# Last row tile of the output finished, evacuated and stored in two column halves held in separate PSUM banks

A Trainium2 kernel in raw Bass, reviewed for correctness before it was run.

## The reference

~~~python
import numpy as np
import jax
import jax.numpy as jnp
def _softmax(x, axis=-1):
    return jax.nn.softmax(x, axis=axis)
def _gelu(x):
    return jax.nn.gelu(x, approximate=True)
def _silu(x):
    return jax.nn.silu(x)
def _sigmoid(x):
    return jax.nn.sigmoid(x)
def _layernorm(x, axis=-1, eps=1e-05):
    m = jnp.mean(x, axis=axis, keepdims=True)
    v = jnp.var(x, axis=axis, keepdims=True)
    return (x - m) / jnp.sqrt(v + eps)
def _scatter_add(tgt, idx, src, axis=0):
    return tgt.at[idx].add(src)
def _segment_sum(src, seg, n):
    return jax.ops.segment_sum(src, seg, n)
kernel_name = 'mk_prb_d1_jaxref_r8_7a434a'
def setup_inputs(seed: int=0):
    np.random.seed(seed)
    _w = jnp.asarray
    def _L0_attn_setup():
        import jax, jax.numpy as jnp
        import numpy as np
        B, N, D = (8, 128, 512)
        H = 8
        HEAD_DIM = D // H
        E = HEAD_DIM // H
        key = jax.random.key(seed)
        ks = jax.random.split(key, 7)
        s = 0.02
        return {'x': jax.random.normal(ks[0], (B, N, D), dtype=jnp.float32), 'Wqk_w': jax.random.normal(ks[1], (2 * HEAD_DIM, D), dtype=jnp.float32) * s, 'Wqk_b': jnp.zeros((2 * HEAD_DIM,), dtype=jnp.float32), 'Wv_w': jax.random.normal(ks[2], (HEAD_DIM, D), dtype=jnp.float32) * s, 'Wv_b': jnp.zeros((HEAD_DIM,), dtype=jnp.float32), 'Wo_w': jax.random.normal(ks[3], (D, HEAD_DIM), dtype=jnp.float32) * s, 'Wo_b': jnp.zeros((D,), dtype=jnp.float32)}
    _L0_attn_in = _L0_attn_setup()
    def _L0_ffn_setup():
        import jax, jax.numpy as jnp
        import numpy as np
        TOP_K = 2
        key = jax.random.key(seed)
        k0, k1, k2 = jax.random.split(key, 3)
        B, S, D, H, E = (4, 256, 512, 512, 8)
        sc = 1.0 / np.sqrt(D).astype(np.float32)
        x = jax.random.normal(k0, (B, S, D), dtype=jnp.float32)
        W_gate = jax.random.normal(k1, (D, E), dtype=jnp.float32) * sc
        b_gate = jnp.zeros((E,), dtype=jnp.float32)
        W_e = jax.random.normal(k2, (E, D, H), dtype=jnp.float32) * sc
        b_e = jnp.zeros((E, H), dtype=jnp.float32)
        return {'x': x, 'W_gate': W_gate, 'b_gate': b_gate, 'W_e': W_e, 'b_e': b_e}
    _L0_ffn_in = _L0_ffn_setup()
    _d = {'L0_attn_x': _L0_attn_in['x'], 'L0_attn_Wqk_w': _L0_attn_in['Wqk_w'], 'L0_attn_Wqk_b': _L0_attn_in['Wqk_b'], 'L0_attn_Wv_w': _L0_attn_in['Wv_w'], 'L0_attn_Wv_b': _L0_attn_in['Wv_b'], 'L0_attn_Wo_w': _L0_attn_in['Wo_w'], 'L0_attn_Wo_b': _L0_attn_in['Wo_b'], 'L0_ffn_W_gate': _L0_ffn_in['W_gate'], 'L0_ffn_b_gate': _L0_ffn_in['b_gate'], 'L0_ffn_W_e': _L0_ffn_in['W_e'], 'L0_ffn_b_e': _L0_ffn_in['b_e']}
    _x0 = _d['L0_attn_x']
    _d['L0_attn_x'] = jax.random.normal(jax.random.fold_in(jax.random.key(seed), 1), (4, 512, 512), dtype=_x0.dtype)
    del _x0
    return _d
def reference(L0_attn_x, L0_attn_Wqk_w, L0_attn_Wqk_b, L0_attn_Wv_w, L0_attn_Wv_b, L0_attn_Wo_w, L0_attn_Wo_b, L0_ffn_W_gate, L0_ffn_b_gate, L0_ffn_W_e, L0_ffn_b_e):
    def _L0_attn_ref(x, Wqk_w, Wqk_b, Wv_w, Wv_b, Wo_w, Wo_b):
        import jax, jax.numpy as jnp
        import numpy as np
        B, N, D = (8, 128, 512)
        H = 8
        HEAD_DIM = D // H
        E = HEAD_DIM // H
        b, n, _ = x.shape
        qk = (x @ Wqk_w.T + Wqk_b).reshape(b, n, H, E, 2)
        q = jnp.transpose(qk[..., 0], (0, 2, 1, 3))
        k = jnp.transpose(qk[..., 1], (0, 2, 1, 3))
        v = (x @ Wv_w.T + Wv_b).reshape(b, n, H, E)
        v = jnp.transpose(v, (0, 2, 1, 3))
        scores = jnp.einsum('bhqd,bhkd->bhqk', q, k)
        attn = jax.nn.softmax(scores, axis=-1) / jnp.asarray(HEAD_DIM ** 0.5, x.dtype)
        out = jnp.einsum('bhsl,bhlv->bhsv', attn, v)
        out = jnp.transpose(out, (0, 2, 1, 3)).reshape(b, n, H * E)
        return out @ Wo_w.T + Wo_b
    def _L0_ffn_ref(x, W_gate, b_gate, W_e, b_e):
        import jax, jax.numpy as jnp
        import numpy as np
        TOP_K = 2
        logits = x @ W_gate + b_gate
        _, top_idx = jax.lax.top_k(logits, TOP_K)
        y_all = jax.nn.relu(jnp.einsum('bsd,edh->bseh', x, W_e) + b_e)
        y = jnp.take_along_axis(y_all, top_idx[..., None], axis=2)
        return y.mean(axis=2)
    x = L0_attn_x
    xn = _layernorm(x, axis=-1)
    x = x + _L0_attn_ref(xn, L0_attn_Wqk_w, L0_attn_Wqk_b, L0_attn_Wv_w, L0_attn_Wv_b, L0_attn_Wo_w, L0_attn_Wo_b) + _L0_ffn_ref(xn, L0_ffn_W_gate, L0_ffn_b_gate, L0_ffn_W_e, L0_ffn_b_e)
    return x
_drawn_inputs = setup_inputs
def setup_inputs(seed=0):
    import zlib
    import numpy as np
    out = dict(_drawn_inputs(seed))
    spreads = {'L0_attn_Wqk_b': (0.0, 0.8),
     'L0_attn_Wv_b': (0.0, 0.8),
     'L0_attn_Wo_b': (0.0, 0.1),
     'L0_ffn_b_gate': (0.0, 0.1),
     'L0_ffn_b_e': (0.0, 0.1)}
    factors = {'L0_attn_Wqk_w': 8.0, 'L0_attn_Wv_w': 8.0, 'L0_attn_Wo_w': 8.0}
    for name, (base, spread) in spreads.items():
        noise = np.random.default_rng([zlib.crc32(name.encode()), seed]).standard_normal(out[name].shape)
        drawn = base * np.exp(spread * noise) if base else spread * noise
        out[name] = jnp.asarray(drawn.astype(out[name].dtype))
    for name, factor in factors.items():
        out[name] = (out[name] * factor).astype(out[name].dtype)
    return out
~~~

## The kernel before

This version passed the check below.

Parts that the change does not touch are left out, as marked.

~~~python
from contextlib import ExitStack
import concourse.bass as bass
from concourse import mybir
F32 = mybir.dt.float32
F32R = mybir.dt.float32r
BF16 = mybir.dt.bfloat16
F16 = mybir.dt.float16
I32 = mybir.dt.int32
U32 = mybir.dt.uint32
ALU = mybir.AluOpType
ACT = mybir.ActivationFunctionType
AX = mybir.AxisListType
P = 128
B, N, D = 4, 512, 512
T = B * N
NT = T // P
KC = D // P
H, HE = 8, 8
HD = H * HE
G = 2
HG = H // G
NE, F = 8, 512
QT = N // P
NS = (2 * T + NE * (P - 1)) // P
NSE = NS + NS % 2
NF = 8
NC = 2 * NT
EPS = 1e-5
BY_128 = 1.5 * 2.0 ** 30
VC = HE + 1
V0 = 2 * HD
GC = V0 + H * VC
PW = GC + NE
RI = 6
RW = 5
RING = 3
GROUPS = ((0, 2), (2, 4), (4, 6), (6, 8), (8, 12), (12, 16))
RX = 14
XF = 12
LATE = 4
NW = 2 * LATE
SCALES_AT = {0: 4, 2: 5}
SPLIT_STEP = dict(zip((5, 7, 9, 11, 13, 15), range(NW - 2)))
W_STEP = {0: 0, 1: 1, 3: 2, 5: 3, 7: 4, 9: 5, 11: 6, 12: 7}
LATE_STEP = {13: (LATE,), 14: (LATE + 1,), 15: (LATE + 2, LATE + 3)}
TOPS_AT = {8: (0,), **{i: (2 * i - 17, 2 * i - 16) for i in range(9, NT)}}
AFTER = NE - 1
K_LAY, Q_LAY = (0, 1, 1, 1), (0, 2, 0, 2)
FREE_0, FREE_1 = NT, 2 * NT
SCORES_AT = 5, 21
FIRST_UNIT_AT = NS - 2
assert SCORES_AT[0] + H * QT // 2 <= SCORES_AT[1] and SCORES_AT[1] + H * QT // 2 <= FIRST_UNIT_AT
TURNED_AT = {(0, 1): ("max", 1, 1), (0, 5): ("k", 3, 0), (0, 7): ("q", 3, 0), (1, 0): ("max", 2, 0), (1, 1): ("k", 3, 1), (1, 4): ("q", 3, 1), (2, 0): ("max", 2, 1), (2, 7): ("max", 3, 0), (3, 3): ("max", 3, 1)}
OUT_AT = (("o", 1), ("turn", 3), ("out", 5), ("out", 5), ("out", 7), ("out", 7))
LAST_OUT_AT = (("o", 2), ("turn", 3), ("out", 4), ("out", 4), ("out", 6), ("out", 7))
TURNS_AT = {18: ("k", 1), 20: ("q", 1), 32: ("k", 2), 34: ("q", 2)}
SCORES_IN = (0, 0, 2, 2, 2, 2, 1, 2, 1, 2, 1, 0, 1, 1, 2, 1, 2, 0, 2, 0, 1, 2, 0, 2, 1, 1, 1, 1, 2, 0, 1, 1, 1, 2, 2, 0, 2, 1, 2, 2, 2, 1, 1, 1, 0, 2, 0, 2, 1, 2, 1, 2, 0, 0, 0, 0, 0, 0, 0, 0, 0, 0, 0, 0)
FREE_AT = {e: (2 * T + (e + 1) * (P - 1)) // P for e in (3, 4, 5)}
BY_ROWS = [(b, g) for b in range(B - 1) for g in range(G)]
def attention_and_experts(nc, x, wqk, bqk, wv, bv, wo, bo, wg, bg, we, be, out):
    x_rows = x.rearrange("b n d -> (b n) d")
    out_rows = out.rearrange("b n d -> (b n) d")
    xn_dram = nc.dram_tensor("xn_rows", (T, D), F32).ap()
    y_dram = nc.dram_tensor("expert_rows", (NS * P, F), F32).ap()
    ctx = ExitStack()
    with ctx:
        def sb(name, shape, dt, where=ctx):
            return where.enter_context(nc.sbuf_tensor(name, shape, dt))
        def sem(name):
            return ctx.enter_context(nc.semaphore(name))
# ... lines 71 to 162 left out
        ps_l = ctx.enter_context(nc.psum_tensor("ps_l", [P, 4, 512], F32))
        ps_r = ctx.enter_context(nc.psum_tensor("ps_r", [P, RING, 512], F32))
        ps_o = ctx.enter_context(nc.psum_tensor("ps_o", [P, 512], F32))
# ... lines 166 to 230 left out
        values_wide = sem("values_wide")
        o_kept = sem("o_kept")
        o_laid = sem("o_laid")
        acc_in = [sem(f"acc_in{i}") for i in range(NT)]
# ... lines 235 to 237 left out
        res_made = sem("res_made")
        last_made = sem("last_made")
        res_out = [sem(f"res_out{s}") for s in range(4)]
        def first_values(b):
            return v_first[:, b - 1] if b else v_first_0[:]
# ... lines 243 to 267 left out
            return []
        def tile_maxima(n):
            for b in range(2):
                k = n - SCORES_AT[b]
                if 0 <= k < H * QT // 2:
                    return batch_scores(b, 2 * k, 2)
            return []
        def spread_scores():
            halves = [[] for t in range(2 * 2 * HG * B)]
            left = [("score", b, g * HG + j, i) for b in range(2, B) for g in range(G) for i in range(QT) for j in range(HG)]
            for t, count in enumerate(SCORES_IN):
                for _ in range(count):
                    taken = [item[2] % HG for item in halves[t]] + [2 * (t % 2), 2 * (t % 2) + 1]
                    item = [item for item in left if item[2] % HG not in taken][0]
                    left.remove(item)
                    halves[t].append(item)
            return halves
        half_scores = spread_scores()
        TAIL = ("o", 0), ("o", 1), ("turn", 0), ("out", 0), ("turn", 1), ("out", 1), ("out", 2), ("out", 3)
        LAST = 2 * HG * B - 1
        query_halves = [slice(N // 2 * part, N // 2 * (part + 1)) for part in range(2)]
        ring = [("k", 0, 0), ("k", 0, 1), ("q", 0, 0), ("q", 0, 1)]
        for n in range(NS):
            ring += tile_scores(n) + tile_jobs(n)
        for b in range(B):
            for u in range(2 * HG):
                t = 2 * (2 * HG * b + u)
                ring += half_scores[t] + unit_jobs(b, u) + half_scores[t + 1]
        in_tiles = 4 + sum(len(tile_scores(n) + tile_jobs(n)) for n in range(NS))
        last_jobs = [job for u in range(HG, 2 * HG) for job in unit_jobs(B - 1, u)]
        in_bank = {item: n % (RING + 1) if n < in_tiles else (n - in_tiles) % RING for n, item in enumerate(ring)}
        in_bank |= {job: n % (RING - 1) for n, job in enumerate(last_jobs)}
        user_before = {item: [other for other in ring[:n] if in_bank[other] == in_bank[item]][-1:] for n, item in enumerate(ring)}
        KEPT = ("k", "q", "max", "turn", "first")
        score_no = {item: n for n, item in enumerate(item for item in ring if item[0] == "score")}
        misc_no = {item: n for n, item in enumerate(item for item in ring if item[0] != "score")}
        act_no = {item: n for n, item in enumerate(item for item in ring if item[0] in KEPT)}
        dve_no = {item: n for n, item in enumerate(item for item in ring if item[0] not in KEPT)}
        group_scores = {(b, g): [item for item in ring if item[0] == "score" and item[1] == b and item[2] // HG == g] for b in range(B) for g in range(G)}
        def ring_bank(item):
            return ps_r[:, in_bank[item], :] if in_bank[item] < RING else ps_o[:]
        def wait_kept(eng, item):
            if item[0] in KEPT:
                eng.wait_ge(freed_by_act, act_no[item] + 1)
            else:
                eng.wait_ge(freed_by_dve, dve_no[item] + 1)
        def wait_bank(eng, item):
            for other in user_before[item]:
                wait_kept(eng, other)
        def wait_moved(eng, b, g):
            eng.wait_ge(max_moved, 16 * 2 * QT * (G * b + g + 1))
        def wait_filled(eng, job):
            eng.wait_ge(misc_filled, misc_no[job] + 1)
        def wait_tail(eng, kind, part):
            eng.wait_ge(misc_filled, len(misc_no) + TAIL.index((kind, part)) + 1)
        first_half_2 = ps_r[:, in_bank[ring[0]], 0:D // 2]
        def logit_pair(half):
            return (ps_t, ps_y)[half]
        def last_sums(part):
            return (ps_o[:], ps_r[:, RING - 1, :])[part]
        def tail_bank(i):
            return (ps_l[:, 2, :], ps_r[:, 2, :], ps_o[:], ps_l[:, 3, :])[i]
        def v_columns(ap):
            return ap[:, :, V0:GC].rearrange("p c (h e) -> p c h e", e=VC)
        ramp_ps, lower_ps = ps_t[:, 0, 0:NSE], ps_t[:, 0, NE * NE:2 * NE * NE].rearrange("p (e f) -> p e f", e=NE)
        pairs_ps, tokens_ps = ps_t[:, 0, P:2 * P], ps_t[:, 0, 3 * P + 2 * NC:3 * P + 3 * NC]
        ramp_pairs = pairs_ps.bitcast(F16).rearrange("p (c k) -> p c k", k=2)
        token_pairs = tokens_ps[:, 0:NC // 2].bitcast(F16).rearrange("p (j k) -> p j k", k=2)
        place = ps_t[:, 0, 2 * P:2 * P + NT * NE].rearrange("p (i e) -> p i e", e=NE)
        slot_f = ps_t[:, 0, 3 * P:3 * P + NC].rearrange("p (r i) -> p r i", r=2)
        assert NSE <= NE * NE and 2 * NE * NE <= P and NT * NE <= P and T <= 2 ** 11 and (NT - 2) % 2 == 0
        slot_t = ps_t[:, 0, 3 * P + NC:3 * P + 2 * NC].rearrange("p (r i) -> p r i", r=2)
        wp_ps = ps_r[:, 0:2, :].rearrange("p a (c n) -> p (a c) n", c=2)[:, :, 0:3 * HD]
        def x_buf(i):
            at = i % RX
            if at < RI:
                return row_in[:, at, :]
            return w_split[:, NE - 1, (at - RI) // KC, (at - RI) % KC, :].bitcast(F32)
        def x_landed(eng, i):
            eng.wait_ge(x_in[i % RX], 16 * (i // RX + 1))
# ... lines 348 to 358 left out
        def norm_group(i):
            return [first <= i < end for first, end in GROUPS].index(True)
        def lay_out(eng, step, steps, b, which):
            s, first, hi_at, lo_at, laid = ((0, 0.0, (2, 10), 18, q_laid[b]) if which == "q" else
# ... lines 363 to 374 left out
        def _(sp):
            def load_x(i):
                if i >= RX:
                    sp.wait_ge(xn_made, i - RX + 1)
                sp.dma_start(x_buf(i), x_rows[i * P:(i + 1) * P, :]).then_inc(x_in[i % RX], 16)
            def load_w(c):
                if c >= RW:
                    sp.wait_ge(w_hi_made, c - RW + 1)
                e, half = divmod(c, 2)
                src = we[e].rearrange("(c p) h -> p c h", p=P)[:, 2 * half:2 * half + 2, :]
                sp.dma_start(w_split[:, e, 1, 2 * half:2 * half + 2, :].bitcast(F32), src).then_inc(w_in[c % RW], 16)
            def load_late(e):
                if e == NE - 1:
                    sp.wait_ge(xn_made, RX)
                sp.dma_start(w_split[:, e, 1, :, :].bitcast(F32), we[e].rearrange("(c p) h -> p c h", p=P)).then_inc(late_in[e - LATE], 16)
            for i in range(XF):
                load_x(i)
            for i in range(NT):
                sp.wait_ge(xn_made, i + 1)
                sp.dma_start(xn_dram[i * P:(i + 1) * P, :], row_mid[:, i % 4, :]).then_inc(xn_out[i % 4], 16)
                if i + XF < NT:
                    load_x(i + XF)
# ... lines 397 to 400 left out
            def load_bias_e(k):
                es = slice(NE // 2 * k, NE // 2 * (k + 1))
                sp.dma_start(bias_e[:, es, :], be[es, :].rearrange("(a e) h -> a e h", a=1).to_broadcast([P, NE // 2, F])).then_inc(bias_e_in[k], 16)
            sp.wait_ge(projected, NT)
            sp.wait_ge(proj_kept, NT)
            load_bias_e(0)
            sp.wait_ge(rows_turned, 2)
            load_bias_e(1)
            def move_max(b, g):
                if (b, g) != (0, 0):
                    sp.wait_ge(max_moved, 16 * 2 * QT * (G * b + g))
                wait_kept(sp, ("max", b, g))
                for s in range(2):
                    for i in range(QT):
                        rows = slice((s * QT + i) * HG, (s * QT + i + 1) * HG)
                        sp.dma_start(q_t[b][s:P:32, g, i * P:(i + 1) * P].bitcast(F32), max_rows[rows, g, :].bitcast(F32)).then_inc(max_moved, 16)
            def load_acc(i):
                sp.dma_start(acc[:, i, :], x_rows[i * P:(i + 1) * P, :]).then_inc(acc_in[i], 16)
            MOVES_AT = {15: (0, 0), 23: (0, 1), 31: (1, 0)}
            ACC_AT = {FREE_AT[3] - 1: range(0, 7), FREE_AT[4] - 1: range(7, 15), FREE_AT[5] - 1: range(15, NT)}
            for n in range(NS):
                sp.wait_ge(y_done, n + 1)
                sp.dma_start(y_dram[n * P:(n + 1) * P, :], row_mid[:, n % 4, :]).then_inc(y_out[n % 4], 16)
                if n in MOVES_AT:
                    move_max(*MOVES_AT[n])
                for i in ACC_AT.get(n, ()):
                    load_acc(i)
            def store(i):
                if i < NT - QT:
                    wait_kept(sp, ("out", i // QT, i % QT))
                elif i < NT - 1:
                    sp.wait_ge(res_made, i - (NT - QT) + 1)
                else:
                    sp.wait_ge(last_made, 1)
                sp.dma_start(out_rows[i * P:(i + 1) * P, :], res[:, i % 4, :]).then_inc(res_out[i % 4], 16)
            move_max(1, 1)
            move_max(2, 0)
            for i in range(NT):
                if i == QT:
                    move_max(2, 1)
                store(i)
            for s in range(4):
                sp.wait_ge(res_out[s], 16 * NT // 4)
        @block.gpsimd
        def _(pool):
            steps = [0]
            def link(ins):
                steps[0] += 1
                ins.then_inc(pool_step, 1)
                pool.wait_ge(pool_step, steps[0])
            link(pool.memset(ident[:], 0.0))
            pool.affine_select(out=ident[:], in_=ident[:], compare_op=ALU.not_equal, fill=1.0, base=0,
                               pattern=[[-1, P]], channel_multiplier=1).then_inc(consts_ready, 1)
            pool.memset(eps_t[:], EPS).then_inc(consts_ready, 1)
            link(pool.memset(ones[:], 1.0))
            pool.affine_select(out=before[:], in_=ones[:], compare_op=ALU.is_gt, fill=0.0, base=0,
                               pattern=[[1, P]], channel_multiplier=-1).then_inc(consts_ready, 1)
            link(pool.iota(ramp_i[:], pattern=[[1, P]], base=0, channel_multiplier=0))
            pool.tensor_copy(ramp[:], ramp_i[:]).then_inc(consts_ready, 1)
            pool.iota(token_i[:], pattern=[[0, 2], [P, NT]], base=0, channel_multiplier=1).then_inc(consts_ready, 1)
            link(pool.memset(lower[:], 1.0))
# ... lines 462 to 480 left out
            def low_half(c):
                e, half = divmod(c, 2)
                pool.wait_ge(w_in[c % RW], 16 * (c // RW + 1))
                pool.wait_ge(w_hi_made, c + 1)
                cs = slice(2 * half, 2 * half + 2)
                pool.tensor_tensor(w_split[:, e, 1, cs, :], w_split[:, e, 1, cs, :].bitcast(F32), w_split[:, e, 0, cs, :].bitcast(F32),
                                   ALU.subtract).then_inc(w_lo_made, 1)
            for w in (wp_hi, wp_lo):
# ... lines 489 to 583 left out
        def _(act):
# ... lines 585 to 597 left out
            def split_w(c):
# ... lines 599 to 603 left out
                act.activation(w_split[:, e, 0, 2 * half:2 * half + 2, :], w_split[:, e, 1, 2 * half:2 * half + 2, :].bitcast(F32),
                               ACT.Copy).then_inc(w_hi_made, 1)
            def hi(i):
                act.wait_ge(turned, i + 1)
                if i >= 2:
                    act.wait_ge(projected, i - 1)
                act.activation(t_hi[:, i % 2, :], ps_t[:, i % 2, :], ACT.Copy).then_inc(hi_made, 1)
            def projection_halves():
                act.wait_ge(weights_turned, 1)
                act.activation(wp_hi[:, :, 0:V0], wp_ps[:, :, 0:V0], ACT.Copy).then_inc(weights_split, 1)
                act.activation(v_columns(wp_hi[:])[:, :, :, 0:HE], wp_ps[:, :, V0:3 * HD].rearrange("p c (h e) -> p c h e", e=HE),
                               ACT.Copy).then_inc(weights_split, 1)
            for i in range(NT):
                act.wait_ge(norm_ready, 2 * (norm_group(i) + 1))
# ... lines 618 to 625 left out
                if i == 1:
                    act.wait_ge(gate_turned, 1)
                    act.activation(wp_hi[:, :, GC:PW], gate_t, ACT.Copy).then_inc(weights_split, 1)
                if i >= 1:
                    hi(i - 1)
                if i == 1:
                    act.wait_ge(bias_spread, 1)
                    act.activation(bias_p[:], bias_ps, ACT.Copy).then_inc(bias_kept, 1)
                if i == 2:
                    act.dma_start(bias_o[:], row(bo)).then_inc(bias_o_in, 16)
# ... lines 636 to 640 left out
            act.wait_ge(pairs_ready, 2)
            act.activation(ramp_ps, ramp[:, 0:NSE], ACT.Copy).then_inc(ramp_ready, 1)
            act.activation(pairs_ps, ramp_2[:].rearrange("p c k -> p (c k)").bitcast(F32), ACT.Copy).then_inc(ramp_ready, 1)
            act.activation(tokens_ps[:, 0:NC // 2], token_2[:].rearrange("p r i -> p (r i)").bitcast(F32), ACT.Copy).then_inc(ramp_ready, 1)
            act.activation(lower_ps, lower[:], ACT.Copy).then_inc(ramp_ready, 1)
            for c in range(NW - 2, NW):
                split_w(c)
            act.wait_ge(bias_o_in, 16)
            act.activation(bias_o[:], bias_o[:], ACT.Copy, scale=0.5).then_inc(half_bias, 1)
            act.wait_ge(wo_turned, 1)
            act.activation(by_columns(wo_hi), wo_ps, ACT.Copy).then_inc(wo_split, 1)
            for c in range(NW, NW + 4):
                split_w(c)
            def rows_high(n):
                if n == 0:
                    act.wait_ge(half_turned, 1)
                    act.activation(t_hi[:, 0, 0:D // 2], ps_t[:, 0, 0:D // 2], ACT.Copy).then_inc(half_hi, 1)
                    act.wait_ge(rows_turned, 1)
                    act.activation(t_hi[:, 0, D // 2:D], first_half_2, ACT.Copy).then_inc(rows_hi, 1)
                    return
                act.wait_ge(rows_turned, n + 1)
                if n >= 2:
                    act.wait_ge(y_made, n - 1)
                act.activation(t_hi[:, n % 2, :], ps_t[:, n % 2, :], ACT.Copy).then_inc(rows_hi, 1)
            def relu(n):
                act.wait_ge(y_biased, n + 1)
                act.activation(row_mid[:, n % 4, :], row_mid[:, n % 4, :], ACT.Relu, scale=0.5).then_inc(y_relu, 1)
            def keep(kind, b, g):
# ... lines 669 to 674 left out
                if kind == "k":
                    if b == 2:
                        act.wait_ge(y_made, FREE_1)
                    dst = k_t[b][:, g, :]
                elif kind == "q" or kind == "max" and (b, g) not in BY_ROWS:
                    dst = q_t[b][:, g, :]
                elif kind == "max":
                    if b >= 1:
                        wait_moved(act, b - 1, g)
                    act.activation(max_rows[:, g, :], ring_bank(job)[0:2 * QT * HG, 0:P], ACT.Copy).then_inc(freed_by_act, 1)
                    return
                else:
                    if b >= 1:
                        wait_filled(act, ("out", b - 1, QT - 1))
                    dst = o_t[:]
                act.activation(dst, ring_bank(job), ACT.Copy).then_inc(freed_by_act, 1)
            def exponentials(n, half):
                act.wait_ge(logits_ready, 2 * n + half - 1)
                if n == 1:
                    act.wait_ge(y_made, NS)
                if half == 0 and n >= 2:
                    act.wait_ge(pv_done, n - 1)
                for cs in query_halves if (n, half) == (LAST, 1) else [slice(0, N)]:
                    act.activation(probs[:, n % 2, 2 * half:2 * half + 2, cs], logit_pair(half)[:, :, cs], ACT.Exp).then_inc(exp_done, 1)
            for job in ring[0:4]:
                keep(*job)
# ... lines 701 to 715 left out
            def keep_o(units):
                act.wait_ge(pv_done, units)
                b = (units - 1) // (2 * HG)
                if b >= 1:
                    wait_filled(act, ("o", b - 1, 0))
                act.activation(o_sum[:, 0, :], ps_o[:], ACT.Copy).then_inc(o_kept, 1)
            for b in range(B):
                for u in range(2 * HG):
                    n = 2 * HG * b + u
                    for half in range(2):
                        if 2 * n + half > 2:
                            exponentials(n, half)
                        if half == 0:
                            for job in unit_jobs(b, u):
                                if job[0] in KEPT:
                                    keep(*job)
                    if (u == 0 and b >= 1) or (b, u) == (B - 1, HG):
                        keep_o(n)
            for part in range(2):
                act.wait_ge(pv_done, LAST + 1 + part)
                act.activation(o_sum[:, 1, query_halves[part]], last_sums(part)[:, query_halves[part]], ACT.Copy).then_inc(o_kept, 1)
            wait_filled(act, ("out", B - 2, QT - 1))
            for part in range(2):
                wait_tail(act, "turn", part)
                act.activation(o_t[:, query_halves[part]], ps_y[:, part, query_halves[part]], ACT.Copy).then_inc(o_kept, 1)
            act.wait_ge(res_out[(NT - 1) % 4], 16 * ((NT - 1) // 4))
            wait_tail(act, "out", QT - 1)
            act.activation(res[:, (NT - 1) % 4, :], tail_bank(QT - 1), ACT.Copy).then_inc(last_made, 1)
        @block.vector
        def _(dve):
            steps = [0]
            def link(ins):
                steps[0] += 1
                ins.then_inc(dve_step, 1)
                dve.wait_ge(dve_step, steps[0])
            def moments(i):
                x_landed(dve, i)
                link(dve.bn_stats(stats[:, i % 4, :], x_buf(i)))
                dve.bn_aggr(mv[:, i, :], stats[:, i % 4, :]).then_inc(dve_step, 1)
                steps[0] += 1
            def variance(g):
                ts = slice(*GROUPS[g])
                dve.wait_ge(dve_step, steps[0])
                dve.tensor_scalar(ps_o[:, ts], mv[:, ts, 1], EPS, None, ALU.add).then_inc(var_ready, 1)
            ENDS = {end - 1 for first, end in GROUPS[2:]}
            def later_moments(i):
# ... lines 762 to 765 left out
            def scales(g):
                ts = slice(*GROUPS[g])
                r, mean = small[:, 2, ts], mv[:, ts, 0]
                d, a, c, s = (ps_o[:, k * NT:(k + 1) * NT][:, ts] for k in range(4))
                dve.wait_ge(var_ready, g + 1)
                dve.wait_ge(root_ready, g + 1)
# ... lines 772 to 812 left out
            for i in range(NT):
# ... lines 814 to 819 left out
                for k in TOPS_AT.get(i, ()):
                    top(k)
            top_f = ps_o[:, 0:2 * NT].rearrange("p (r i) -> p r i", r=2)
            def choose(first, end, chosen):
                ts = slice(first, end)
# ... lines 825 to 882 left out
            dve.wait_ge(wo_split, 1)
            dve.tensor_tensor(by_columns(wo_lo), wo_ps, by_columns(wo_hi).bitcast(F32), ALU.subtract).then_inc(wo_split, 1)
            dve.wait_ge(tokens_found, 2)
            dve.tensor_copy(gather_i[:, NF:NS], ps_y[:, 1, NF:NS]).then_inc(gather_ready, 1)
# ... lines 887 to 950 left out
            def lay_both(b):
                job = ("o", b, 0)
                wait_filled(dve, job)
                if b >= 1:
                    wait_filled(dve, ("turn", b - 1, 0))
                lay_sums(ring_bank(job), slice(0, QT)).then_inc(freed_by_dve, 1)
                wait_kept(dve, job)
                link(dve.tensor_copy(o_tok[:, :, 0:HD].bitcast(F32R), o_exact[:]))
                dve.tensor_tensor(o_tok[:, :, HD:2 * HD], o_exact[:], o_tok[:, :, 0:HD], ALU.subtract).then_inc(o_laid, 1)
            def lay_o(b, g):
# ... lines 961 to 963 left out
                if b >= 1 and g == 0:
                    wait_filled(dve, ("turn", b - 1, 0))
                link(dve.reciprocal(o_inv[:, :, :, 0], sums[:, :, :, HE]))
                cs = slice(g * HG * HE, (g + 1) * HG * HE)
# ... lines 968 to 971 left out
                dve.tensor_tensor(o_tok[:, :, HD + g * HG * HE:HD + (g + 1) * HG * HE], o_exact[:, :, cs],
                                  o_tok[:, :, cs], ALU.subtract).then_inc(o_laid, 1)
            def result(b, i):
                n = QT * b + i
                job = ("out", b, i)
                dve.wait_ge(y_added[n], 32)
                if n >= 4:
                    dve.wait_ge(res_out[n % 4], 16 * (n // 4))
                wait_filled(dve, job)
                dve.tensor_tensor(res[:, n % 4, :], ring_bank(job), acc[:, n, :], ALU.add).then_inc(freed_by_dve, 1)
            def serve(jobs):
                for kind, b, g in jobs:
# ... lines 984 to 1013 left out
            for i in range(QT - 1):
                n = QT * (B - 1) + i
                dve.wait_ge(y_added[n], 32)
                dve.wait_ge(res_out[n % 4], 16 * (n // 4))
                wait_tail(dve, "out", i)
                dve.tensor_tensor(res[:, n % 4, :], tail_bank(i), acc[:, n, :], ALU.add).then_inc(res_made, 1)
        @block.tensor
        def _(pe):
# ... lines 1022 to 1037 left out
            pe.wait_ge(sums_ready, 4)
            pe.matmul(bias_ps, one_row, bias_row, start=True, stop=True).then_inc(bias_spread, 1)
            def turn(i):
                pe.wait_ge(xn_made, i + 1)
                if i >= 2:
# ... lines 1043 to 1068 left out
            def fill(kind, b, g):
# ... lines 1070 to 1075 left out
                elif kind in ("k", "q", "max"):
# ... lines 1077 to 1083 left out
                    for i in range(QT):
                        mm = pe.transpose(bank[:, i * P:(i + 1) * P], src[:, i, g * P:(g + 1) * P], ident[:])
                elif kind == "o":
                    pe.wait_ge(o_kept, b + 1)
                    for i in range(QT):
                        mm = pe.transpose(bank[:, i * P:(i + 1) * P], o_sum[:, 0, i * P:(i + 1) * P], ident[:])
                elif kind == "turn":
                    pe.wait_ge(o_laid, b + 1)
                    for i in range(QT):
                        mm = pe.transpose(bank[:, i * P:(i + 1) * P], o_tok[:, i, :], ident[:])
                else:
                    wait_kept(pe, ("turn", b, 0))
                    ts = slice(g * P, (g + 1) * P)
                    pe.matmul(bank, o_t[:, ts], wo_hi[:], start=True, stop=False)
                    mm = pe.matmul(bank, o_t[:, ts], wo_lo[:], start=False, stop=True)
                mm.then_inc(misc_filled, 1)
            def scores(item):
# ... lines 1101 to 1105 left out
                wait_bank(pe, item)
                pe.matmul(ring_bank(item), q_t[b][rows, g, i * P:(i + 1) * P], k_t[b][rows, g, :], start=True, stop=True).then_inc(scores_ready, 1)
            def first_logits(job):
                rows = slice(32 * job[2], 32 * job[2] + 32)
                wait_moved(pe, 0, 0)
                wait_bank(pe, job)
                pe.matmul(ring_bank(job), k_t[0][rows, 0, 0:P], q_t[0][rows, 0, :], start=True, stop=True).then_inc(misc_filled, 1)
            def logits(b, u, half):
                g, kt = divmod(u, QT)
                n = 2 * HG * b + u
                if n >= 2:
                    pe.wait_ge(exp_done, 2 * n + half - 3)
                elif half == 1:
                    pe.wait_ge(y_biased, NS)
                else:
# ... lines 1121 to 1126 left out
                for k in range(2):
                    j = 2 * half + k
                    rows = slice(32 * j, 32 * j + 32)
                    mm = pe.matmul(logit_pair(half)[:, k, :], k_t[b][rows, g, kt * P:(kt + 1) * P], q_t[b][rows, g, :], start=True, stop=True)
                mm.then_inc(logits_ready, 1)
            def values(b, u):
# ... lines 1133 to 1138 left out
                if n == 0:
                    wait_kept(pe, [item for item in ring if in_bank[item] == RING][-1])
                elif u == 0 or (b, u) == (B - 1, HG):
                    pe.wait_ge(o_kept, b + u // HG)
                both = b < B - 1
                if u == 0 and both:
                    pe.wait_ge(values_wide, 2 * (b + 3 if b else 2))
                by_halves = (b, g) == (B - 1, G - 1)
                if by_halves and kt == 0:
                    wait_kept(pe, [item for item in ring if in_bank[item] == RING - 1][-1])
                for part, cs in enumerate(query_halves if by_halves else [slice(0, N)]):
                    if n == LAST and part == 1:
                        pe.wait_ge(exp_done, 2 * n + 1)
                    for j in range(HG):
                        values_of = proj[:, QT * b + kt, V0 + (g * HG + j) * VC:V0 + (g * HG + j + 1) * VC]
                        if both and g == 1:
                            values_of = second_values(b)[:, kt, j, :]
                        elif both and kt == 0:
                            values_of = first_values(b)[:, j, :]
                        rows = slice(32 * j, 32 * j + (2 * VC if both and (g == 1 or kt == 0) else VC))
                        mm = pe.matmul(last_sums(part)[rows, cs], values_of, probs[:, n % 2, j, cs],
                                       start=(u == 0 if both else kt == 0), stop=(u == 2 * HG - 1 if both else kt == QT - 1))
                    if n == LAST or cs.stop == N:
                        mm.then_inc(pv_done, 1)
            def last_rows(part):
                pe.wait_ge(y_added[NT - 1], 32)
                pe.wait_ge(exp_done, 2 * LAST - 1)
                cs = query_halves[part]
                pe.matmul(tail_bank(QT - 1)[:, cs], ident[:], acc[:, NT - 1, cs], start=(part == 0), stop=False)
            def unread(count, columns=D, bank=ps_r[:, 2, :]):
                for _ in range(count):
                    pe.matmul(bank[:, 0:columns], ones[:], ones[:].unsqueeze(1).to_broadcast([P, columns // P, P]), start=True, stop=True)
            pe.wait_ge(wo_doubled, 1)
            pe.wait_ge(lo_made, NT)
            for c in range(KC):
                mm = pe.transpose(ps_t[:, 1, c * P:(c + 1) * P], weight_buf(2)[:, c * P:(c + 1) * P], ident[:])
            mm.then_inc(wo_turned, 1)
            pe.wait_ge(mask_ready, 2)
            counts = ps_y[:, 0, 0:(NT + 1) * NE].rearrange("p (i e) -> p i e", e=NE)
            last = NT - 1
            pe.matmul(counts[:, :, :], before[:], mask[:, :, :], start=True, stop=False)
            for i in range(last):
                behind = NT - i
                pe.matmul(counts[:, i + 1:NT + 1, :], ones[:], mask[:, i:i + 1, :].to_broadcast([P, behind, NE]), start=False, stop=False)
            unread(2)
            pe.wait_ge(mask_ready, 3)
            pe.matmul(counts[:, last, :], before[:], mask_last[:, 0, :], start=False, stop=False)
            mm = pe.matmul(counts[:, NT, :], ones[:], mask_last[:, 0, :], start=False, stop=True)
            mm.then_inc(counted, 1)
            unread(12)
# ... lines 1189 to 1206 left out
            def turn_rows(n):
                pe.wait_ge(rows_in[n % RI], 16 * (n // RI + 1))
                if n >= 2:
                    pe.wait_ge(rows_lo, n - 1)
                elif n == 1:
                    pe.wait_ge(wo_split, 2)
                if n == 0:
                    wait_kept(pe, ring[0])
                for c in range(KC):
                    at = ps_t[:, n % 2, c * P:(c + 1) * P]
                    if n == 0 and c >= KC // 2:
                        at = first_half_2[:, (c - KC // 2) * P:(c - KC // 2 + 1) * P]
                    mm = pe.transpose(at, row_in[:, n % RI, c * P:(c + 1) * P], ident[:])
                    if n == 0 and c == KC // 2 - 1:
                        mm.then_inc(half_turned, 1)
# ... lines 1222 to 1280 left out
            for kind, part in TAIL:
                if kind == "o":
                    pe.wait_ge(o_kept, B + 1 + part)
                    pe.wait_ge(freed_by_act, len(act_no))
                    pe.wait_ge(freed_by_dve, len(dve_no))
                    for i in range(QT // 2 * part, QT // 2 * (part + 1)):
                        mm = pe.transpose(ps_r[:, part, i * P:(i + 1) * P], o_sum[:, 1, i * P:(i + 1) * P], ident[:])
                    if part == 1:
                        mm.then_inc(misc_filled, 1)
                        last_rows(0)
                        continue
                elif kind == "turn":
                    pe.wait_ge(o_laid, B + 1 + part)
                    for i in range(QT // 2 * part, QT // 2 * (part + 1)):
                        mm = pe.transpose(ps_y[:, part, i * P:(i + 1) * P], o_tok[:, i, :], ident[:])
                    if part == 0:
                        mm.then_inc(misc_filled, 1)
                        last_rows(1)
                        continue
                else:
                    pe.wait_ge(o_kept, B + 3 + part // 2)
                    ts = slice(part * P, (part + 1) * P)
                    pe.matmul(tail_bank(part), o_t[:, ts], wo_hi[:], start=(part < QT - 1), stop=False)
                    mm = pe.matmul(tail_bank(part), o_t[:, ts], wo_lo[:], start=False, stop=True)
                mm.then_inc(misc_filled, 1)
_INS = ['L0_attn_x', 'L0_attn_Wqk_w', 'L0_attn_Wqk_b', 'L0_attn_Wv_w', 'L0_attn_Wv_b', 'L0_attn_Wo_w', 'L0_attn_Wo_b',
        'L0_ffn_W_gate', 'L0_ffn_b_gate', 'L0_ffn_W_e', 'L0_ffn_b_e']
_OUTS = [((B, N, D), 'float32')]
def kernel(**inputs):
    import numpy as _np
    import concourse.bacc as _bacc
    from concourse import mybir as _mybir
    from concourse.bass_utils import run_bass_kernel_spmd as _run
    nc = _bacc.Bacc("TRN2", target_bir_lowering=False, num_devices=1)
    arrays, args = {}, []
    for name in _INS:
        a = _np.ascontiguousarray(inputs[name])
        arrays[f"in_{name}_dram"] = a
        args.append(nc.dram_tensor(f"in_{name}_dram", a.shape, _mybir.dt.from_np(a.dtype), kind="ExternalInput").ap())
    for i, (shape, dtype) in enumerate(_OUTS):
        dt = _mybir.dt.from_np(_np.dtype(dtype))
        args.append(nc.dram_tensor(f"out_{i}_dram", shape, dt, kind="ExternalOutput").ap())
# ... lines 1323 to 1326 left out
~~~

## The change

The end of the kernel is a serial chain for row tile 15: two output matmuls, one ScalarE copy out of PSUM and one store. The change cuts that tile into column halves, with the first in `ps_l[:, 3, :]` and the second in `ps_r[:, 0, :]`. ScalarE can then copy the first half while TensorE finishes the second, and the first half's store can start sooner. A ninth `TAIL` entry, a second `last_made` increment and a second store on `res_out[3]` carry the extra synchronisation.

~~~diff
--- before.py
+++ after.py
@@ -282,9 +282,9 @@
                     left.remove(item)
                     halves[t].append(item)
             return halves
         half_scores = spread_scores()
-        TAIL = ("o", 0), ("o", 1), ("turn", 0), ("out", 0), ("turn", 1), ("out", 1), ("out", 2), ("out", 3)
+        TAIL = ("o", 0), ("o", 1), ("turn", 0), ("out", 0), ("turn", 1), ("out", 1), ("out", 2), ("out", 3), ("out", 4)
         LAST = 2 * HG * B - 1
         query_halves = [slice(N // 2 * part, N // 2 * (part + 1)) for part in range(2)]
         ring = [("k", 0, 0), ("k", 0, 1), ("q", 0, 0), ("q", 0, 1)]
         for n in range(NS):
@@ -325,9 +325,9 @@
             return (ps_t, ps_y)[half]
         def last_sums(part):
             return (ps_o[:], ps_r[:, RING - 1, :])[part]
         def tail_bank(i):
-            return (ps_l[:, 2, :], ps_r[:, 2, :], ps_o[:], ps_l[:, 3, :])[i]
+            return (ps_l[:, 2, :], ps_r[:, 2, :], ps_o[:], ps_l[:, 3, :], ps_r[:, 0, :])[i]
         def v_columns(ap):
             return ap[:, :, V0:GC].rearrange("p c (h e) -> p c h e", e=VC)
         ramp_ps, lower_ps = ps_t[:, 0, 0:NSE], ps_t[:, 0, NE * NE:2 * NE * NE].rearrange("p (e f) -> p e f", e=NE)
         pairs_ps, tokens_ps = ps_t[:, 0, P:2 * P], ps_t[:, 0, 3 * P + 2 * NC:3 * P + 3 * NC]
@@ -430,18 +430,22 @@
                     wait_kept(sp, ("out", i // QT, i % QT))
                 elif i < NT - 1:
                     sp.wait_ge(res_made, i - (NT - QT) + 1)
                 else:
-                    sp.wait_ge(last_made, 1)
+                    for part in range(2):
+                        sp.wait_ge(last_made, part + 1)
+                        cs = query_halves[part]
+                        sp.dma_start(out_rows[i * P:(i + 1) * P, cs], res[:, i % 4, cs]).then_inc(res_out[i % 4], 16)
+                    return
                 sp.dma_start(out_rows[i * P:(i + 1) * P, :], res[:, i % 4, :]).then_inc(res_out[i % 4], 16)
             move_max(1, 1)
             move_max(2, 0)
             for i in range(NT):
                 if i == QT:
                     move_max(2, 1)
                 store(i)
             for s in range(4):
-                sp.wait_ge(res_out[s], 16 * NT // 4)
+                sp.wait_ge(res_out[s], 16 * (NT // 4 + (s == (NT - 1) % 4)))
         @block.gpsimd
         def _(pool):
             steps = [0]
             def link(ins):
@@ -738,10 +742,12 @@
             for part in range(2):
                 wait_tail(act, "turn", part)
                 act.activation(o_t[:, query_halves[part]], ps_y[:, part, query_halves[part]], ACT.Copy).then_inc(o_kept, 1)
             act.wait_ge(res_out[(NT - 1) % 4], 16 * ((NT - 1) // 4))
-            wait_tail(act, "out", QT - 1)
-            act.activation(res[:, (NT - 1) % 4, :], tail_bank(QT - 1), ACT.Copy).then_inc(last_made, 1)
+            for part in range(2):
+                cs = query_halves[part]
+                wait_tail(act, "out", QT - 1 + part)
+                act.activation(res[:, (NT - 1) % 4, cs], tail_bank(QT - 1 + part)[:, cs], ACT.Copy).then_inc(last_made, 1)
         @block.vector
         def _(dve):
             steps = [0]
             def link(ins):
@@ -1163,9 +1169,9 @@
             def last_rows(part):
                 pe.wait_ge(y_added[NT - 1], 32)
                 pe.wait_ge(exp_done, 2 * LAST - 1)
                 cs = query_halves[part]
-                pe.matmul(tail_bank(QT - 1)[:, cs], ident[:], acc[:, NT - 1, cs], start=(part == 0), stop=False)
+                pe.matmul(tail_bank(QT - 1 + part)[:, cs], ident[:], acc[:, NT - 1, cs], start=True, stop=False)
             def unread(count, columns=D, bank=ps_r[:, 2, :]):
                 for _ in range(count):
                     pe.matmul(bank[:, 0:columns], ones[:], ones[:].unsqueeze(1).to_broadcast([P, columns // P, P]), start=True, stop=True)
             pe.wait_ge(wo_doubled, 1)
@@ -1296,12 +1302,17 @@
                     if part == 0:
                         mm.then_inc(misc_filled, 1)
                         last_rows(1)
                         continue
+                elif part >= QT - 1:
+                    cs = query_halves[part - QT + 1]
+                    pe.wait_ge(o_kept, B + 4)
+                    pe.matmul(tail_bank(part)[:, cs], o_t[:, N - P:N], wo_hi[:, cs], start=False, stop=False)
+                    mm = pe.matmul(tail_bank(part)[:, cs], o_t[:, N - P:N], wo_lo[:, cs], start=False, stop=True)
                 else:
                     pe.wait_ge(o_kept, B + 3 + part // 2)
                     ts = slice(part * P, (part + 1) * P)
-                    pe.matmul(tail_bank(part), o_t[:, ts], wo_hi[:], start=(part < QT - 1), stop=False)
+                    pe.matmul(tail_bank(part), o_t[:, ts], wo_hi[:], start=True, stop=False)
                     mm = pe.matmul(tail_bank(part), o_t[:, ts], wo_lo[:], start=False, stop=True)
                 mm.then_inc(misc_filled, 1)
 _INS = ['L0_attn_x', 'L0_attn_Wqk_w', 'L0_attn_Wqk_b', 'L0_attn_Wv_w', 'L0_attn_Wv_b', 'L0_attn_Wo_w', 'L0_attn_Wo_b',
         'L0_ffn_W_gate', 'L0_ffn_b_gate', 'L0_ffn_W_e', 'L0_ffn_b_e']
~~~

## The check

The check is the build for the chip, then a run in the instruction-level simulator with its race detector on. The run must end, and the outputs must be finite and agree with the reference within bounds. The ways it can end:

A. it passes
B. a data race: two accesses to the same memory (SBUF, PSUM or DRAM) that nothing orders, a PSUM bank conflict among them
C. a semaphore race: a wait that different increments can meet, or an increment or clear that is not ordered with a wait and can change what the wait sees
D. deadlock or hang: instructions wait on each other for ever, whether the build finds the cycle, the simulator stops, or the run times out
E. NaN or inf turns up in an output or on the way
F. wrong values: finite, but they differ from the reference by more than the check allows
G. a read of memory that was never written or still holds another tile's data, or an access out of bounds
H. the build refuses the kernel: no space, an operand or instruction that the hardware rules do not allow, or a check of the builder such as low-precision accumulation
I. the chip stops the program with an error

## The review, before the run

**Second half's new bank, `ps_r[:, 0, :]` (least trusted place).**
- The `("o", 0)` step transposes into columns 0:256 of this bank, and VectorE reads them back. `last_rows(1)` now writes columns 256:512 of the same bank, so a late VectorE read would be a bank conflict.
- `last_rows(1)` runs on the in-order PE stream after `pe.wait_ge(o_laid, B + 1 + part)` with part 0, which is 5.
- `o_laid` gets three increments from `lay_both` for batches 0 to 2 and one from `lay_o(B - 1, 0)`. The fifth therefore belongs to tail part 0.
- That increment follows `o_tok`, which is computed from the sums in this bank. The visible laying code waits on the PSUM reads first, through `link` or `wait_kept`. The tail's own VectorE lines are hidden, but `turn` 0 already depends on them for `o_tok`.
- Part 1 is read from `ps_r[:, 1, :]`, a different bank.
- Earlier ring users of bank 0 are closed by `freed_by_act, len(act_no)` and `freed_by_dve, len(dve_no)`, waited on before `("o", 0)`.

**Accumulation bits.**
- By the Trainium skill's PSUM page, a start matmul clears the written bits of the whole 2 KiB bank. Previously both halves shared a bank, so only part 0 could start. Now each has its own bank and `start=True` is right for both.
- Between `last_rows(0)` and `("out", 3)`, PE writes `ps_y` banks, `ps_r[:, 0]`, `ps_l[:, 2]`, `ps_r[:, 2]` and `ps_o`, never `ps_l[:, 3]`.
- `ps_y` cannot alias `ps_l[:, 3]`. If it did, `turn` 1 would already have destroyed columns 256:512 in the earlier version, which passed.
- Between `last_rows(1)` and `("out", 4)`, nothing else writes `ps_r[:, 0]`. Both seeds survive until the `start=False` matmuls.

**First half's bank.** `last_rows(0)` still waits for `exp_done` at `2 * LAST - 1`, the final exponential that reads `ps_t`. Nothing changes there.

**`misc_filled`.** `("out", 4)` is appended at the end, so earlier `TAIL.index` values do not move. PE issues nine increments in `TAIL` order; the two `continue` branches increment first. ScalarE waits for +8 and +9.

**`o_kept`.** `keep_o` gives 4, the last sums give 2 and the `o_t` halves give 2, for a total of 8. Both new matmul pairs wait for `B + 4` = 8. Part 3 previously waited for `B + 3 + 3 // 2`, the same number.

**ScalarE against PE.** ScalarE reads `ps_l[:, 3, 0:256]` while PE writes `ps_r[:, 0, 256:512]`. These are different banks, so they do not collide.

**`res` slot 3.**
- ScalarE waits for `res_out[3]` at 16 × 3 = 48, met only by stores 3, 7 and 11. Store 15 cannot be issued until `last_made` rises.
- While the first store reads columns 0:256, ScalarE writes 256:512. The bytes are disjoint.

**`last_made` and `res_out`.**
- SP waits for 1 and then 2, against two ScalarE increments.
- Slot 3 receives 3 + 2 = 5 stores, which is 80. The final wait is 16 × (4 + 1) = 80, and the other slots wait for 64.
- The two last stores share a semaphore in flight, but the only wait after them needs the full total, so a partial count cannot satisfy it.

**Indices and shapes.**
- `query_halves` gives 0:256 and 256:512. N equals D, so these halves also cover the output columns.
- `part - QT + 1` is 0 and 1 for parts 3 and 4. `o_t[:, N - P:N]` is the old slice 384:512.
- `wo_hi[:, cs]` matches the output columns because `wo_hi[:]` was already the moving operand for naturally ordered output.
- ScalarE reads only columns that PE wrote. VectorE uses `tail_bank` 0 to 2 only.

**Numerics.** Each element receives the same three terms in the same order: identity times `acc`, then hi, then lo.

**Deadlock.** Each new wait depends on earlier work in another stream. PE never waits for the ScalarE copies of the last tile, so no cycle appears.

Chances: A 94%, B 2.5%, C 0.8%, D 0.7%, E 0.2%, F 0.8%, G 0.4%, H 0.5%, I 0.1%.

Forecast: A

## The result

The version passed the check.

## An earlier try

An earlier version of this change failed with a data race:

~~~text
PsumBankConflict: PSUM bank conflict (core 0): Activation READ(ps_l) and the earlier PE WRITE(ps_l) both use PSUM bank 3, partitions 0-31, and nothing orders them: the earlier instruction is PE instruction #1568 and engine Activation is only synchronized with PE instructions through #1566. Two engines may not access one 2048-byte PSUM bank within the same 32-partition quadrant at the same time, reads included and whether or not their bytes overlap (here partitions 0-127 on PE and 0-127 on Activation): the bank is one single-ported RAM per partition and the hardware does not arbitrate. On trn2 the NEFF runs to completion and NRT reports TRAINIUM_NC_ERROR_TYPE_PSUM_COLLISION (NRT_EXEC_COMPLETED_WITH_ERR, code 1004), a colliding read can return corrupted data and a colliding Activation or DVE write is mostly dropped; measured for every pairing of a PE write, an Activation read or write and a DVE read or write in one block, clean across quadrants and across banks. Order the two with a semaphore wait, or put them on different banks. (neuron-cc's scheduler fences such pairs, in a pass concourse does not run; Tile serializes the accesses to each PSUM bank.)
[cut]
~~~

From that version to this one:

~~~diff
--- before.py
+++ after.py
@@ -320,19 +320,19 @@
             eng.wait_ge(misc_filled, misc_no[job] + 1)
         def wait_tail(eng, kind, part):
             eng.wait_ge(misc_filled, len(misc_no) + TAIL.index((kind, part)) + 1)
         first_half_2 = ps_r[:, in_bank[ring[0]], 0:D // 2]
         def logit_pair(half):
             return (ps_t, ps_y)[half]
         def last_sums(part):
             return (ps_o[:], ps_r[:, RING - 1, :])[part]
         def tail_bank(i):
-            return (ps_l[:, 2, :], ps_r[:, 2, :], ps_o[:], ps_l[:, 3, :])[i]
+            return (ps_l[:, 2, :], ps_r[:, 2, :], ps_o[:], ps_l[:, 3, :], ps_r[:, 0, :])[i]
         def v_columns(ap):
             return ap[:, :, V0:GC].rearrange("p c (h e) -> p c h e", e=VC)
         ramp_ps, lower_ps = ps_t[:, 0, 0:NSE], ps_t[:, 0, NE * NE:2 * NE * NE].rearrange("p (e f) -> p e f", e=NE)
         pairs_ps, tokens_ps = ps_t[:, 0, P:2 * P], ps_t[:, 0, 3 * P + 2 * NC:3 * P + 3 * NC]
         ramp_pairs = pairs_ps.bitcast(F16).rearrange("p (c k) -> p c k", k=2)
         token_pairs = tokens_ps[:, 0:NC // 2].bitcast(F16).rearrange("p (j k) -> p j k", k=2)
         place = ps_t[:, 0, 2 * P:2 * P + NT * NE].rearrange("p (i e) -> p i e", e=NE)
         slot_f = ps_t[:, 0, 3 * P:3 * P + NC].rearrange("p (r i) -> p r i", r=2)
         assert NSE <= NE * NE and 2 * NE * NE <= P and NT * NE <= P and T <= 2 ** 11 and (NT - 2) % 2 == 0
@@ -740,19 +740,19 @@
                 act.activation(o_sum[:, 1, query_halves[part]], last_sums(part)[:, query_halves[part]], ACT.Copy).then_inc(o_kept, 1)
             wait_filled(act, ("out", B - 2, QT - 1))
             for part in range(2):
                 wait_tail(act, "turn", part)
                 act.activation(o_t[:, query_halves[part]], ps_y[:, part, query_halves[part]], ACT.Copy).then_inc(o_kept, 1)
             act.wait_ge(res_out[(NT - 1) % 4], 16 * ((NT - 1) // 4))
             for part in range(2):
                 cs = query_halves[part]
                 wait_tail(act, "out", QT - 1 + part)
-                act.activation(res[:, (NT - 1) % 4, cs], tail_bank(QT - 1)[:, cs], ACT.Copy).then_inc(last_made, 1)
+                act.activation(res[:, (NT - 1) % 4, cs], tail_bank(QT - 1 + part)[:, cs], ACT.Copy).then_inc(last_made, 1)
         @block.vector
         def _(dve):
             steps = [0]
             def link(ins):
                 steps[0] += 1
                 ins.then_inc(dve_step, 1)
                 dve.wait_ge(dve_step, steps[0])
             def moments(i):
                 x_landed(dve, i)
@@ -1164,19 +1164,19 @@
                         rows = slice(32 * j, 32 * j + (2 * VC if both and (g == 1 or kt == 0) else VC))
                         mm = pe.matmul(last_sums(part)[rows, cs], values_of, probs[:, n % 2, j, cs],
                                        start=(u == 0 if both else kt == 0), stop=(u == 2 * HG - 1 if both else kt == QT - 1))
                     if n == LAST or cs.stop == N:
                         mm.then_inc(pv_done, 1)
             def last_rows(part):
                 pe.wait_ge(y_added[NT - 1], 32)
                 pe.wait_ge(exp_done, 2 * LAST - 1)
                 cs = query_halves[part]
-                pe.matmul(tail_bank(QT - 1)[:, cs], ident[:], acc[:, NT - 1, cs], start=(part == 0), stop=False)
+                pe.matmul(tail_bank(QT - 1 + part)[:, cs], ident[:], acc[:, NT - 1, cs], start=True, stop=False)
             def unread(count, columns=D, bank=ps_r[:, 2, :]):
                 for _ in range(count):
                     pe.matmul(bank[:, 0:columns], ones[:], ones[:].unsqueeze(1).to_broadcast([P, columns // P, P]), start=True, stop=True)
             pe.wait_ge(wo_doubled, 1)
             pe.wait_ge(lo_made, NT)
             for c in range(KC):
                 mm = pe.transpose(ps_t[:, 1, c * P:(c + 1) * P], weight_buf(2)[:, c * P:(c + 1) * P], ident[:])
             mm.then_inc(wo_turned, 1)
             pe.wait_ge(mask_ready, 2)
@@ -1300,20 +1300,20 @@
                     for i in range(QT // 2 * part, QT // 2 * (part + 1)):
                         mm = pe.transpose(ps_y[:, part, i * P:(i + 1) * P], o_tok[:, i, :], ident[:])
                     if part == 0:
                         mm.then_inc(misc_filled, 1)
                         last_rows(1)
                         continue
                 elif part >= QT - 1:
                     cs = query_halves[part - QT + 1]
                     pe.wait_ge(o_kept, B + 4)
-                    pe.matmul(tail_bank(QT - 1)[:, cs], o_t[:, N - P:N], wo_hi[:, cs], start=False, stop=False)
-                    mm = pe.matmul(tail_bank(QT - 1)[:, cs], o_t[:, N - P:N], wo_lo[:, cs], start=False, stop=(part == QT))
+                    pe.matmul(tail_bank(part)[:, cs], o_t[:, N - P:N], wo_hi[:, cs], start=False, stop=False)
+                    mm = pe.matmul(tail_bank(part)[:, cs], o_t[:, N - P:N], wo_lo[:, cs], start=False, stop=True)
                 else:
                     pe.wait_ge(o_kept, B + 3 + part // 2)
                     ts = slice(part * P, (part + 1) * P)
                     pe.matmul(tail_bank(part), o_t[:, ts], wo_hi[:], start=True, stop=False)
                     mm = pe.matmul(tail_bank(part), o_t[:, ts], wo_lo[:], start=False, stop=True)
                 mm.then_inc(misc_filled, 1)
 _INS = ['L0_attn_x', 'L0_attn_Wqk_w', 'L0_attn_Wqk_b', 'L0_attn_Wv_w', 'L0_attn_Wv_b', 'L0_attn_Wo_w', 'L0_attn_Wo_b',
         'L0_ffn_W_gate', 'L0_ffn_b_gate', 'L0_ffn_W_e', 'L0_ffn_b_e']
 _OUTS = [((B, N, D), 'float32')]
~~~

## Which parts matter

Each of these was run through the same check:

- the change without its part at lines 434 to 443 (from `sp.wait_ge(last_made, 1)`) of the kernel before: failed with a data race ("RaceCondition: Single-core race (core 0) / READ(res) without proper synchronization with prior op WRITE(res) which is Activation instruction #250, but this READ is only synchronized with Activation instructions through #249. The current op is SDMA packets on HWDGE queue of SP (qSPDynamicHW) engines 0,1,2,3,4,5,6,7,8,9,10,11,12,13,14,15 (#164 on engine 0). / Prior Instruction I-1498 : ACT Activation wait:S[misc_filled]>=56 out=[dt.float32@res_set+1792:[[2048, 128], [1, 256]]] in=[dt.float32@ps_r_set+256:[[1536, 128], [1, 256]], 0, 1, 0] func=ActivationFun")
- the change without its part at lines 742 to 743 (from `wait_tail(act, "out", QT - 1)`) of the kernel before: deadlocked ("DeadlockException: Deadlock detected! / simulate(): machine quiescent with 5 timeline(s) still parked — deadlock: /   core 0 I-309: parked on SemWait { wait: SyncWait { sync_type: semaphore, id: 240, ant_name: Some("last_made"), wait_mode: sem_ge_imm, wait_value: Some(2), wait_reg: None }, receive_overhead_ns: 0 }")
- the change without its part at lines 1300 to 1303 (from `else:`) of the kernel before: was refused by the build ("IndexError: slice (Some(512), Some(640), None) for dimension 1 is out of range [0, 512] for [128, 512] /   line 1329, in kernel: attention_and_experts(nc, *args) /   line 1026, in attention_and_experts: @block.tensor")

## Why

**Separate banks for the two halves.** The riskiest overlap is ScalarE copying the first half while TensorE finishes the second. `wait_tail(act, "out", QT - 1 + part)` for part 0 covers only the matmuls through `("out", 3)`, and PE goes straight on to `("out", 4)`. No semaphore orders the copy against that later pair.

Placement makes this safe. `tail_bank(3)` is `ps_l[:, 3, :]` and `tail_bank(4)` is `ps_r[:, 0, :]`. The earlier try kept both halves in `tail_bank(QT - 1)` and failed with `PsumBankConflict`: Activation READ(ps_l) against PE WRITE(ps_l) in bank 3, with Activation "only synchronized with PE instructions through #1566" while the PE write was #1568. Disjoint columns did not help, because the rule goes by bank and quadrant.

**Reuse of `ps_r[:, 0, :]`.** The `("o", 0)` step transposes into columns 0:256 of this bank, for VectorE to read. `last_rows(1)` writes columns 256:512 of it only after `pe.wait_ge(o_laid, B + 1 + part)` with part 0.

Choosing `ps_r[:, 1, :]` would have been a bad slip. `("o", 1)` writes columns 256:512 there, and nothing before `last_rows(1)` waits for part 1 to be laid out (not run).

**Start flags.** A start matmul clears written bits over its whole bank in the quadrants it writes, here all four, as the Trainium skill's PSUM page states. With one bank, `start=(part == 0)` was needed so that the second seed would not clear the first seed's bits. With two banks, each seed can carry `start=True`. The later `wo_hi` and `wo_lo` matmuls use `start=False`, so they add to the seed. Keeping the old flag with the new banks was not run.

**`last_made` against the copies.** ScalarE increments it once per half, and SP waits for 1 and then 2.
- Without the new SP store, one wait for 1 releases a store of the whole row. That run raced on `res` with the write at `res_set+1792`. Slot 3 starts at 3 × 512 = 1536, so 1792 is column 256: the second half.
- Without the new ScalarE copies, ScalarE's stream ends with a single copy and a single increment. SP, whose loop ends on tile 15, passes the wait for 1, issues the first half's store and parks on `last_made` >= 2. ScalarE is the only engine shown incrementing it and has nothing left to issue.

**`TAIL` and the PE branch.** The new entry is last, so all earlier indices stay put. The second copy waits for `len(misc_no) + 9`; the race report prints `misc_filled>=56`, which puts `len(misc_no)` at 47. Without the new PE branch, part 4 falls into the general case and slices `o_t` at 4 × 128 = 512 to 640, which the build refused with the printed `IndexError`.

**Final drain.** Slot 3 receives 3 + 2 = 5 stores, or 80, and SP waits for 16 × (4 + 1) = 80. The old total of 64 could have been met with a store still in flight. That slip was not run on its own, because the left-out SP part covered both the stores and this wait.

**What the evidence does not settle.** The VectorE lines of the tail are left out. That all reads of `ps_r[:, 0, 0:256]` end before the fifth `o_laid` is supported by the visible waits and by the race detector's pass, not by every line. No run shows how much time is saved.

## On a chip

No chip run is shown, so the chip's numerical result and the time gained by the split are both open. The bank placement matters there too: the Trainium skill's PSUM page says the hardware does not arbitrate a same-bank, same-quadrant access by two engines, but reports an error and may return wrong data.

## The review in hindsight

The review was right, and its choice of least trusted place was sound. The deciding step was "ScalarE reads `ps_l[:, 3, 0:256]` while PE writes `ps_r[:, 0, 256:512]`. These are different banks, so they do not collide." The earlier try failed on exactly this pair of accesses when they shared a bank.

The counts also held: `last_made` at 1 and 2, `misc_filled` at +8 and +9, and `res_out[3]` at 80. The left-out runs confirm the first. The printed 56 does not test the second by itself, since `len(misc_no)` was derived from it, but the passing run agrees with all three.

One step rests on inference: the fifth `o_laid` was assigned to tail part 0 from visible helpers, with the tail's VectorE lines hidden. The review said those lines were hidden, and the passing run agrees with the inference.

## What to carry to other kernels

When a result is split so that one engine reads the first part while TensorE still writes the second, put the parts in different PSUM banks or order them with a semaphore. Disjoint columns of one bank are not enough. When moving a part to another bank, check who last read or wrote that bank and revisit the start flags, since a start clears bits over the whole bank in every quadrant it writes. Then change producer increments, consumer waits and final drain totals together: a missing copy here deadlocked, and an unsplit store raced.
